# A change to a kernel

A Trainium2 kernel in Tile. Each change is traced through the code before it is run; then its result is given, and at the end why.

## The inputs

From the reference program:

~~~python
kernel_name = 'mk_xattn_ffn_d2_seqx_r8_22d154'
~~~

The reference program's inputs, by name, type and shape:

~~~text
x: float32 [32, 56, 256]
ctx_2048: float32 [32, 1500, 256]
mask_BxS2_bk0: bool [32, 1500]
L0_xattn_decay: float32 []
L0_xattn_W_in: float32 [256, 256]
L0_xattn_b_in: float32 [256]
L0_xattn_W_out: float32 [256, 256]
L0_xattn_b_out: float32 [256]
L0_xattn_gamma: float32 [256]
L0_xattn_beta: float32 [256]
L0_ffn_gate_w: float32 [16, 256]
L0_ffn_w_gate: float32 [16, 176, 256]
L0_ffn_w_up: float32 [16, 176, 256]
L0_ffn_w_down: float32 [16, 256, 176]
L1_ffn_gate_w: float32 [2, 256]
L1_ffn_w_gate: float32 [2, 1024, 256]
L1_ffn_w_up: float32 [2, 1024, 256]
L1_ffn_w_down: float32 [2, 256, 1024]
~~~

## The kernel

This version passes the check below. Parts that the changes do not touch are left out, as marked.

~~~python
from contextlib import ExitStack
import concourse.bass as bass
import concourse.tile as tile
from concourse import mybir
from concourse.masks import make_identity
from concourse._compat import with_exitstack
F32 = mybir.dt.float32
U8 = mybir.dt.uint8
BF16 = mybir.dt.bfloat16
I32 = mybir.dt.int32
AF = mybir.ActivationFunctionType
ALU = mybir.AluOpType
AX = mybir.AxisListType
ET = mybir.EngineType
PSUM = bass.MemoryType.PSUM
DRAM = bass.MemoryType.DRAM
P = 128
B, S, D, T = 32, 56, 256, 1500
KD = D // P
NP = B // 2
TOK = 2 * S
NM, JM = 3, 4
NCH = NM * JM
TS = (T - P * JM) // (NM - 1)
TD = P * JM - TS
Q = 32
NE = D // Q
CW = NCH * D
NRING, NXTRA = 5, 4
E0, F0, K0 = 16, 176, 6
E1, F1 = 2, 1024
NQ1 = 4
NU1 = E1 * NQ1
H0 = F0 // 2
W0 = 2 * KD * F0 + 2 * D
W1 = 2 * KD * (F1 // NQ1) + 2 * D
NL = B * S // P
NLP = Q // 2
NOT = 4 * P
NB0 = (B * S * K0 + E0 * (P - 1)) // P
NY1 = 3
NB1 = B * S // P + 1
WP = 2 * D + 2
EPS = 1e-5
BIG = 1e30
GONE = -3e38
JW = 3
WIN = P * JW
LATE = T - WIN
SPAN = 2048
FAR = 1 << 17
ISC = 1.0 / 16.0
@with_exitstack
def xattn_ffn_kernel(
    ctx: ExitStack,
    tc: tile.TileContext,
    x: bass.AP,
# ... lines 58 to 75 left out
):
    nc = tc.nc
    V, A, PE, G = nc.vector, nc.scalar, nc.tensor, nc.gpsimd
    const = ctx.enter_context(tc.tile_pool(name="const", bufs=1))
    small = ctx.enter_context(tc.tile_pool(name="small", bufs=4))
    at2 = ctx.enter_context(tc.tile_pool(name="at2", bufs=2))
    dram = ctx.enter_context(tc.tile_pool(name="scratch", bufs=1, space=DRAM))
    ctx.enter_context(tc.manual_schedule(engines={ET.PE, ET.DVE, ET.Activation, ET.SP}))
    xn0 = dram.tile([NP * P, D], F32, name="xn0")
    xr0 = dram.tile([NP * P, D], F32, name="xr0")
    ys0 = dram.tile([NB0 * P, D], F32, name="ys0")
    xs1 = dram.tile([NB1 * P, WP], F32, name="xs1")
    of = out.rearrange("b s d -> (b s) d")
    cxf = cx.rearrange("b t d -> (b t) d")
    ident = const.tile([P, P], F32, name="ident")
    make_identity(nc, ident)
    ones = const.tile([P, P], F32, name="ones")
    G.memset(ones, 1.0)
    before = const.tile([P, P], F32, name="before")
    G.memset(before, 1.0)
    G.affine_select(
        out=before, in_=before, compare_op=ALU.is_gt, fill=0.0,
        base=0, pattern=[[1, P]], channel_multiplier=-1,
    )
    eps = const.tile([P, 1], F32, name="eps")
    G.memset(eps, EPS)
    valid = const.tile([P, 1], F32, name="valid")
# ... lines 103 to 105 left out
    row = const.tile([P, 1], F32, name="row")
    V.tensor_reduce(row, before, AX.X, ALU.add)
    V.tensor_scalar(row, row, -1.0, float(P - 1), ALU.mult, ALU.add)
    lower = const.tile([P, 1], F32, name="lower")
    V.tensor_scalar(lower, row, 64.0, None, ALU.is_ge)
    tok = const.tile([P, 1], F32, name="tok")
    V.scalar_tensor_tensor(tok, lower, -float(64 - S), row, ALU.mult, ALU.add)
    far = const.tile([P, 1], F32, name="far")
    V.tensor_scalar(far, valid, -float(FAR), float(FAR - 1), ALU.mult, ALU.add)
    e16 = const.tile([P, E0], F32, name="e16")
    V.tensor_tensor_scan(e16, ones[:, 0:E0], ones[:, 0:E0], -1.0, ALU.mult, ALU.add)
    ids = const.tile([P, NP], F32, name="ids")
    V.tensor_scalar(ids, e16, float(P), row, ALU.mult, ALU.add)
    i128 = const.tile([1, NB1], F32, name="i128")
    V.tensor_tensor_scan(
        i128, ones[0:1, 0:NB1], ones[0:1, 0:NB1], -1.0, ALU.mult, ALU.add
    )
    V.tensor_scalar(i128, i128, float(P), None, ALU.mult)
    xr = const.tile([P, NP, D], F32, name="xr")
    G.memset(xr, 0.0)
    gw0_sb = const.tile([P, KD, E0], F32, name="gw0_sb")
    gw1_sb = const.tile([P, KD, E1], F32, name="gw1_sb")
    sel = const.tile([P, NP, E0], F32, name="sel")
    pos = const.tile([P, NP, E0], F32, name="pos")
    lvl = const.tile([P, NP, E0], F32, name="lvl")
    idx = const.tile([P, NB0], I32, name="idx")
    ei = const.tile([1, P], I32, name="ei")
    wgt = const.tile([P, NB0], F32, name="wgt")
    slot = const.tile([P, NL, E0], F32, name="slot")
    back = const.tile([P, NP, K0], I32, name="back")
    early = const.tile([P, NP, K0], I32, name="early")
    terms = const.tile([P, WIN], BF16, name="terms")
    G.memset(terms, 0.0)
    pick = const.tile([P, B], BF16, name="pick")
    V.tensor_copy(pick, ident[:, 0:B])
    mvq = const.tile([P, NP, 4], F32, name="mvq")
    starts = const.tile([1, B], I32, name="starts")
    bad = const.tile([1, 1], I32, name="bad")
    ring = const.tile([P, NRING, CW], F32, name="ring")
    slots = [ring[:, i, :].rearrange("p (j d) -> p j d", d=D) for i in range(NRING)]
    def load_ctx(b, c):
        nc.sync.dma_start(
            out=c.rearrange("p (m j) d -> p m (j d)", j=JM),
            in_=bass.AP(cx.tensor, b * T * D, [[JM * D, P], [TS * D, NM], [1, JM * D]]),
        )
    def start_of(b):
        return nc.sync.value_load(starts[0:1, b : b + 1], min_val=0, max_val=LATE)
    def window(p, h):
        j = (2 * p + h) % 4 * JW
        return slots[p // 2 if p < 8 else p // 2 + 1][:, j : j + JW, :]
    def load_window(b):
        nc.sync.dma_start(
            out=window(b // 2, b % 2).rearrange("p j d -> p (j d)"),
            in_=cxf[bass.ds(start_of(b) + b * T, WIN), :].rearrange("(p j) d -> p (j d)", j=JW),
        )
    def stats(src):
        st = small.tile([P, 6], F32, tag="st", name="st")
        mv = small.tile([P, 4], F32, tag="mv", name="mv")
        V.bn_stats(out=st, in_=src)
        V.bn_aggr(out=mv[:, 0:2], in_=st)
        return mv
    def inverse_root(dst, var):
        A.activation(dst, var, AF.Ln, bias=eps)
        A.activation(dst, dst, AF.Exp, scale=-0.5)
    def turned_rows(pool, ps, tag, xn):
        tp = ps.tile([P, 512], F32, tag=tag, name="tp")
        for k in range(KD):
            PE.transpose(tp[:, k * P : (k + 1) * P], xn[:, k * P : (k + 1) * P], ident)
        xT = pool.tile([P, KD, P], F32, tag="xT", name="xT")
        A.copy(xT.rearrange("p k c -> p (k c)"), tp[:, 0 : KD * P])
        return xT
    def loose(group, i):
        tc.declare_no_dep(i.ins, group=group, reason="no two rows have one place")
        tc.add_to_no_dep_group(group, i.ins)
    A.preload_act_table_set("natural_log_exp_and_others")
    w0p = ctx.enter_context(ExitStack())
    w0_sb = w0p.enter_context(tc.tile_pool(name="w0", bufs=1)).tile([P, E0, W0], F32, name="w0_sb")
    def load_w0_up():
        for m, w in ((0, wg0), (1, wu0)):
            for k in range(KD):
                nc.sync.dma_start(
                    out=w0_sb[:, :, (2 * k + m) * F0 : (2 * k + m + 1) * F0],
                    in_=w[:, k, :].rearrange("p (e f) -> p e f", f=F0),
                )
# ... lines 190 to 204 left out
    with tc.tile_pool(name="p1", bufs=1) as p1, tc.tile_pool(name="p3", bufs=3) as p3, tc.tile_pool(
        name="xn", bufs=4
    ) as xnp, tc.tile_pool(name="z", bufs=4) as zp, tc.tile_pool(name="p1_ps", bufs=5, space=PSUM) as ps, tc.tile_pool(
        name="p1_acc", bufs=2, space=PSUM
    ) as psa, tc.tile_pool(name="p1_own", bufs=1, space=PSUM) as pso, ExitStack() as p1x:
        kd = p1.tile([1, 4], F32, name="kd")
# ... lines 211 to 221 left out
        pw0 = p0.enter_context(tc.tile_pool(name="p0", bufs=1))
        win_sb = pw0.tile([P, KD, D], F32, name="win_sb")
        wout_sb = pw0.tile([P, KD, D], F32, name="wout_sb")
        bin_sb = p1.tile([P, KD], F32, name="bin_sb")
        bout_sb = p1.tile([1, D], F32, name="bout_sb")
        gam = p1.tile([P, D], F32, name="gam")
        bet = p1.tile([P, D], F32, name="bet")
# ... lines 229 to 253 left out
        ccol = p1.tile([P, NCH], F32, name="ccol")
        cz = p1.tile([P, NCH, Q + 1], F32, name="cz")
        G.memset(cz, 0.0)
        cr = ps.tile([P, 512], F32, tag="ps", name="cr")
# ... lines 258 to 265 left out
        cf = ps.tile([P, 512], F32, tag="ps", name="cf")
# ... lines 267 to 273 left out
        sel2 = p1.tile([P, Q], F32, name="sel2")
        V.tensor_reduce(sel2, ident.rearrange("p (g b) -> p b g", b=Q), AX.X, ALU.add)
        pend = {}
        def keep(p, **t):
            pend.setdefault(p, {}).update(t)
        def count_in(b):
            p, h = divmod(b, 2)
            if h == 0:
                keep(p, acc=psa.tile([P, 512], F32, tag="acc", name="acc"))
# ... lines 283 to 296 left out
        wiT = pw0.tile([P, KD, D], F32, name="wiT")
        for e in range(KD):
            wp = ps.tile([P, 512], F32, tag="ps", name="wp")
# ... lines 300 to 304 left out
        wc = p1.tile([P, KD, D], F32, name="wc")
        for k in range(KD):
            wp = ps.tile([P, 512], F32, tag="ps", name="wp")
# ... lines 308 to 313 left out
        cs = p1.tile([P, 2], F32, name="cs")
        V.tensor_reduce(cs[:, 0:1], cz[:, :, 1], AX.X, ALU.add)
        cp = ps.tile([P, 512], F32, tag="ps", name="cp")
        PE.matmul(cp[:, 0:1], lhsT=ones, rhs=cs[:, 0:1], start=True, stop=True)
        V.tensor_copy(cs[:, 1:2], cp[:, 0:1])
        bcol = p1.tile([P, KD], F32, name="bcol")
        V.tensor_scalar(bcol, bin_sb, cs[:, 1:2], 1.0 / T, ALU.mult, ALU.mult)
        vp = ps.tile([P, 512], F32, tag="ps", name="vp")
# ... lines 322 to 327 left out
        cvec = p1.tile([1, D], F32, name="cvec")
        A.copy(cvec, vp[0:1, 0:D])
        sm = p1.tile([3, D], F32, name="sm")
        nc.gpsimd.dma_start(out=sm[2:3], in_=cvec)
        t3 = p1.tile([P, 3], F32, name="t3")
# ... lines 333 to 335 left out
        takes = p1.tile([3, P], F32, name="takes")
        tk = ps.tile([P, 512], F32, tag="ps", name="tk")
# ... lines 338 to 340 left out
        p2 = p1x.enter_context(tc.tile_pool(name="p2", bufs=1))
        ohp = p1x.enter_context(tc.tile_pool(name="oh", bufs=2))
        lev = p2.tile([P, NL, E0], F32, name="lev")
        for l in range(NL):
            G.memset(lev[:, l, :], float(l * P))
        iota = p1.tile([P, P], F32, name="iota")
        V.tensor_tensor_scan(iota, ones, ones, 0.0, ALU.mult, ALU.add)
        i99 = p2.tile([P, 2, NB0], F32, name="i99")
        V.tensor_scalar(i99[:, 0, :], iota[:, 0:NB0], -float(NOT), None, ALU.add)
        om = p2.tile([P, 4], F32, name="om")
# ... lines 351 to 361 left out
        vals = p2.tile([P, NE * P], F32, name="vals")
        vals = vals.rearrange("p (i e o l) -> p i e o l", i=2, e=E0, o=2)
        owned = pso.tile([P, 4, P], F32, name="owned")
        row1 = p2.tile([P, 1], F32, name="row1")
        V.tensor_scalar(row1, row, 1.0, None, ALU.add)
        base0 = p1.tile([P, E0], F32, name="base0")
        V.memset(base0, 0.0)
        zc = {}
        st = p1.tile([P, NP, 6], F32, name="sts")
        mva = p1.tile([P, NP, 2], F32, name="mva")
        rsa = p1.tile([P, NP], F32, name="rsa")
        def first_stats(o):
            for p in range(o, o + 4):
                V.bn_stats(out=st[:, p, :], in_=xr[:, p, :])
                V.bn_aggr(out=mva[:, p, :], in_=st[:, p, :])
            inverse_root(rsa[:, o : o + 4], mva[:, o : o + 4, 1])
        def first_rows(o):
            for p in range(o, o + 2):
                zc[p] = zp.tile([P, D], F32, tag="z", name="z")
                G.tensor_scalar(
                    zc[p], xr[:, p, :], mva[:, p, 0:1], rsa[:, p : p + 1],
                    ALU.subtract, ALU.mult,
                )
                G.tensor_tensor(xr[:, p, :], xr[:, p, :], bet, ALU.add)
        def sum_out(p):
            acc = p3.tile([P, D], F32, tag="acc", name="acc")
            A.copy(acc, pend[p]["acc"][:, 0:D])
            keep(p, acc=acc)
        def sum_in_columns(p):
            sp = ps.tile([P, 512], F32, tag="ps", name="sp")
            for k in range(KD):
                PE.matmul(
                    sp[:, 2 * k : 2 * k + 2], lhsT=pend[p]["acc"][:, k * P : (k + 1) * P],
                    rhs=sel2[:, 0:2], start=True, stop=True,
                )
            sv = p3.tile([P, KD, 2], F32, tag="sv", name="sv")
            V.tensor_scalar(
                sv.rearrange("p k h -> p (k h)"), sp[:, 0 : 2 * KD], 1.0 / T, None, ALU.mult
            )
            keep(p, sv=sv)
        def projected(p):
            sT = ps.tile([P, 512], F32, tag="ps", name="sT")
            for k in range(KD):
                PE.matmul(
                    sT[0:2, 0:D], lhsT=pend[p]["sv"][:, k, :], rhs=wc[:, k, :],
                    start=(k == 0), stop=(k == KD - 1),
                )
            A.copy(sm[0:2, :], sT[0:2, 0:D])
        def to_rows(p):
            bp = ps.tile([P, 512], F32, tag="ps", name="bp")
            PE.matmul(bp[:, 0:D], lhsT=takes, rhs=sm, start=True, stop=True)
            keep(p, bp=bp)
        def first_norm(p):
            V.tensor_tensor(zc[p], zc[p], pend[p]["bp"][:, 0:D], ALU.add)
            mv = stats(zc[p])
            inverse_root(mv[:, 2:3], mv[:, 1:2])
            keep(p, mv=mv)
        def residual(p):
            mv = pend[p]["mv"]
            V.scalar_tensor_tensor(zc[p], zc[p], mv[:, 0:1], gam, ALU.subtract, ALU.mult)
            V.scalar_tensor_tensor(
                xr[:, p, :], zc[p], mv[:, 2:3], xr[:, p, :], ALU.mult, ALU.add
            )
            keep(p, mv=stats(xr[:, p, :]))
        def second_root(p):
            mv = pend[p]["mv"]
            inverse_root(mv[:, 2:3], mv[:, 1:2])
        def second_norm(p):
            mv = pend[p]["mv"]
            xn = xnp.tile([P, D], F32, tag="xn", name="xn")
            (V if p == NP - 1 else G).tensor_scalar(
                xn, xr[:, p, :], mv[:, 0:1], mv[:, 2:3], ALU.subtract, ALU.mult
            )
            keep(p, xn=xn)
        def away(p):
            nc.sync.dma_start(out=xn0[p * P : (p + 1) * P, :], in_=pend[p]["xn"])
        def turned(p):
            keep(p, xT=turned_rows(p3, ps, "ps", pend[p]["xn"]))
        def gate(p):
            lp = ps.tile([P, 512], F32, tag="ps", name="lp")
            for k in range(KD):
                PE.matmul(
                    lp[:, 0:E0], lhsT=pend[p]["xT"][:, k, :], rhs=gw0_sb[:, k, :],
                    start=(k == 0), stop=(k == KD - 1),
                )
            keep(p, lp=lp)
        def best(p):
            lg = lgs[p % 2]
            A.copy(lg[:, 0:E0], pend[p]["lp"][:, 0:E0])
            m8 = small.tile([P, 8], F32, tag="m8", name="m8")
            V.max(out=m8, in_=lg[:, 0:E0])
            nm = small.tile([P, 2], F32, tag="nm8", name="nm")
            V.tensor_scalar(nm[:, 0:1], m8[:, 0:1], -1.0, None, ALU.mult)
            V.memset(m8[:, K0:8], -BIG)
            rp = small.tile([P, E0 + 2], F32, tag="rp", name="rp")
            V.match_replace(out=rp, in_to_replace=m8, in_values=lg, imm_value=GONE)
            V.tensor_scalar(sel[:, p, :], rp[:, 0:E0], 0.5 * GONE, valid, ALU.is_lt, ALU.mult)
            pr = small.tile([P, E0], F32, tag="pr", name="pr")
            A.activation(pr, lg[:, 0:E0], AF.Exp, bias=nm[:, 0:1], accum_out=nm[:, 1:2])
            keep(p, nm=nm, pr=pr)
        def ranks(p):
            rk = ps.tile([P, 512], F32, tag="ps", name="rk")
            PE.matmul(rk[:, 0:E0], lhsT=before, rhs=sel[:, p, :], start=True, stop=True)
            PE.matmul(rk[:, E0 : 2 * E0], lhsT=ones, rhs=sel[:, p, :], start=True, stop=True)
            keep(p, rk=rk)
        def counted(p):
            rk = pend[p]["rk"]
            V.tensor_tensor(pos[:, p, :], rk[:, 0:E0], base0, ALU.add)
            V.tensor_tensor(base0, base0, rk[:, E0 : 2 * E0], ALU.add)
        def places(p):
            nm, pr = pend[p]["nm"], pend[p]["pr"]
            qi = small.tile([P, E0], I32, tag="qi", name="qi")
# ... lines 474 to 476 left out
            off = small.tile([P, E0], F32, tag="off", name="off")
# ... lines 478 to 493 left out
        def ones_at(p, h):
            off = pend[p]["off"][:, NE * h : NE * h + NE]
            oh = ohp.tile([P, NE, P], F32, tag="oh", name="oh")
            n = NE // 2 if h and p < NP - 1 else NE
            V.tensor_tensor(
                oh[:, 0:n], iota.unsqueeze(1).to_broadcast([P, n, P]),
                off[:, 0:n].unsqueeze(2).to_broadcast([P, n, P]), ALU.is_equal,
            )
            for i in range(n, NE):
                G.tensor_scalar(oh[:, i, :], iota, off[:, i : i + 1], None, ALU.is_equal)
            pend[p].setdefault("hots", []).append(oh)
        def busy(n):
            for _ in range(n):
                d = psa.tile([P, 512], F32, tag="acc", name="d")
                PE.matmul(
                    d, lhsT=ident, rhs=slots[B % NRING][:, 0:2, :].rearrange("p j d -> p (j d)"),
                    start=True, stop=True,
                )
        def sorted_in(p, h=None):
            t = pend[p]
            for e in range(E0) if h is None else range(NE * h, NE * h + NE):
                c, g = divmod(e, 4)
                PE.matmul(
                    owned[Q * g : Q * g + Q, c, :],
                    lhsT=vals[:, p % 2, e].rearrange("p o l -> p (o l)"),
                    rhs=t["hots"][e // NE][:, e % NE, :],
                    start=(p == 0 and c == 0), stop=(p == NP - 1 and c == 3),
                )
        lgs = [p1.tile([P, E0 + 2], F32, name=f"lg{i}") for i in range(2)]
        for lg in lgs:
# ... lines 524 to 555 left out
        def some_pieces(n):
            for _ in range(n):
                if pieces:
                    pieces.pop(0)()
# ... lines 560 to 625 left out
        real = p2.tile([P, NL, E0], F32, name="real")
# ... lines 627 to 638 left out
        bp = ps.tile([P, 512], F32, tag="ps", name="bp")
# ... lines 640 to 649 left out
        blk = p2.tile([P, 4], F32, name="blk")
# ... lines 651 to 661 left out
        bl = ps.tile([P, 512], F32, tag="ps", name="bl")
# ... lines 663 to 668 left out
        ex = p2.tile([P, 1], F32, name="ex")
        of_level = p2.tile([P, NL, E0], F32, name="of_level")
# ... lines 671 to 676 left out
        ep = ps.tile([P, 512], F32, tag="ps", name="ep")
# ... lines 678 to 682 left out
    def expert_blocks(nb, nq, f, w, ei, wk, ptr, pgu, pht, py, rows_of, done, ahead, wgt=None, side=None, xT0=None):
# ... lines 684 to 688 left out
        xT, at, hs, hT, y = {}, {}, {}, {}, {}
        def gate_up(i, u):
# ... lines 691 to 694 left out
            gu = pgu.tile([P, 512], F32, tag="gu", name="gu")
# ... lines 696 to 701 left out
            sg = wk.tile([P, fp], F32, tag="sg", name="sg")
            A.activation(sg, gu[:, 0:fp], AF.Silu)
            hs[i, u] = wk.tile([P, fp], F32, tag="hs", name="hs")
# ... lines 705 to 709 left out
        def turn(i, u):
            tp = pht.tile([P, 512], F32, tag="ht", name="tp")
            a = hs.pop((i, u))
            for c in range(2):
                PE.transpose(tp[0:h, c * P : (c + 1) * P], a[:, c * h : (c + 1) * h], ident)
            hT[i, u] = wk.tile([h, 2 * P], F32, tag="hT", name="hT")
            V.tensor_copy(hT[i, u], tp[0:h, 0 : 2 * P])
        def down(i, u):
            if u == 0:
                y[i] = py.tile([P, 512], F32, tag="y", name="y")
            a = hT.pop((i, u))
            for c in range(2):
                PE.matmul(
                    y[i][:, 0:D], lhsT=a[:, c * P : (c + 1) * P],
                    rhs=w[0:h, bass.ds(at[i] + (u * piece + doff + c * D), D)],
                    start=(u == 0 and c == 0), stop=(u == nq - 1 and c == 1),
                )
            if u == nq - 1:
                done(i, y.pop(i))
# ... lines 729 to 733 left out
        for t in range(len(units) + 2):
            if t < len(units):
                gate_up(*units[t])
            if 0 <= t - 1 < len(units):
                turn(*units[t - 1])
            if t < len(units) and units[t][1] == nq // 2 and units[t][0] + 1 < nb:
                i = units[t][0] + 1
                if i + ahead - 1 < nb:
                    xb[i + ahead - 1] = rows_of(i + ahead - 1)
                xT[i] = turned_rows(wk, ptr, "tr", xb.pop(i))
            if t >= 2:
                down(*units[t - 2])
            if side:
                side(t)
    def levels_of(p):
        return (TOK * (p + 1) - 1) // P + 1
    def blocks_by(p):
        rows = -(-TOK * (p + 1) * K0 * 7 // (E0 * 6))
        return E0 * (-(-rows // P))
    soon = [p for p in range(NP) if blocks_by(p) <= NB0 - E0]
    NS = len(soon)
    NR = 10
    def result(pool, p, k, n, at):
        g = pool.tile([P, D], F32, tag="g", name="g")
        G.indirect_dma_start(
            out=g, out_offset=None, in_=ys0[0 : n * P, :],
            in_offset=bass.IndirectOffsetOnAxis(ap=at[:, p, k : k + 1], axis=0),
        )
        return g
    def stats_into(mv, src):
        st = small.tile([P, 6], F32, tag="st", name="st")
        V.bn_stats(out=st, in_=src)
        V.bn_aggr(out=mv[:, 0:2], in_=st)
    def roots_by_steps(mv, n=1):
        m, v, y, r = (mv[..., i] if n > 1 else mv[:, i : i + 1] for i in range(4))
        i = y.bitcast(I32)
        yield lambda: V.tensor_scalar(v, v, EPS, None, ALU.add)
        yield lambda: V.tensor_scalar(i, v.bitcast(I32), 1, None, ALU.logical_shift_right)
        yield lambda: V.tensor_scalar(i, i, -1.0, float(0x5F3759DF), ALU.mult, ALU.add)
        c = small.tile([P, NP], F32, tag="nw", name="c")[:, 0:n]
        for _ in range(3):
            yield lambda: V.tensor_tensor(c, y, y, ALU.mult)
            yield lambda: V.tensor_tensor(c, c, v, ALU.mult)
            yield lambda: V.tensor_scalar(c, c, -0.5, 1.5, ALU.mult, ALU.add)
            yield lambda: V.tensor_tensor(y, y, c, ALU.mult)
        yield lambda: V.scalar_tensor_tensor(r, m, -1.0, y, ALU.mult, ALU.mult)
    def roots_of(a, b):
        inverse_root(mvq[:, a:b, 2], mvq[:, a:b, 1])
        V.scalar_tensor_tensor(
            mvq[:, a:b, 3], mvq[:, a:b, 0], -1.0, mvq[:, a:b, 2], ALU.mult, ALU.mult
        )
    def normed(dst, src, mv):
        A.activation(dst, src, AF.Identity, bias=mv[:, 3:4], scale=mv[:, 2:3])
    def query_rows(p, pool):
        xn = pool.tile([P, D], F32, tag="xq_n", bufs=2, name="xn")
        normed(xn, xr[:, p, :], mvq[:, p])
        return xn
    def queries(p, pool, ps, tag, xn):
        tp = ps.tile([P, 512], F32, tag=tag, name="tp")
        for k in range(KD):
            PE.transpose(tp[:, k * P : (k + 1) * P], xn[:, k * P : (k + 1) * P], ident)
        xqs[p] = pool.tile([P, KD, P], F32, tag="xq", bufs=2, name="xq")
        A.activation(
            xqs[p].rearrange("p k c -> p (k c)"), tp[:, 0:D], AF.Copy, scale=ISC
        )
    def turn(p, i, ps, tag, on):
        h, k = divmod(i, KD)
        tp = ps.tile([P, 512], F32, tag=tag, name="tp")
        for j in range(JW):
            PE.transpose(
                tp[:, j * P : (j + 1) * P], window(p, h)[:, j, k * P : (k + 1) * P], ident
            )
        on(cTs[p][:, h, k, :], tp[:, 0:WIN])
# ... lines 807 to 810 left out
    gd = at2.tile([P, D], F32, bufs=1, name="gd")
    toks = at2.tile([P, NP], F32, bufs=1, name="toks")
    far1 = at2.tile([P, 1], F32, bufs=1, name="far1")
    with tc.manual_schedule(
        engines={ET.PE, ET.DVE, ET.Activation, ET.SP, ET.Pool}
    ), tc.tile_pool(name="f0", bufs=3) as wk, tc.tile_pool(name="f0r", bufs=1) as rt, tc.tile_pool(
        name="f0x", bufs=8
    ) as xbp, tc.tile_pool(name="res0", bufs=6) as resp, tc.tile_pool(
        name="f0_tr", bufs=2, space=PSUM
    ) as ptr, tc.tile_pool(name="f0_gu", bufs=2, space=PSUM) as pgu, tc.tile_pool(
        name="f0_ht", bufs=2, space=PSUM
    ) as pht, tc.tile_pool(name="f0_y", bufs=2, space=PSUM) as py:
        zrow = rt.tile([P, WP], F32, name="zrow")
        G.memset(zrow, 0.0)
        G.memset(zrow[:, WP - 1 : WP], float(FAR))
        def rows_of(i):
            xb = xbp.tile([P, D], F32, tag="xb", name="xb")
            G.indirect_dma_start(
                out=xb, out_offset=None, in_=xn0,
                in_offset=bass.IndirectOffsetOnAxis(ap=idx[:, i : i + 1], axis=0),
            )
            return xb
        def done(i, y):
            yb = wk.tile([P, D], F32, tag="yb", name="yb")
            A.copy(yb, y[:, 0:D])
            nc.sync.dma_start(out=ys0[i * P : (i + 1) * P, :], in_=yb)
        ra = rt.tile([P, NP, E0], F32, name="ra")
        rt1 = rt.tile([P, NP, E0], F32, name="rt1")
        t8s = rt.tile([P, NP, 8], F32, name="t8s")
        def ways(a, b):
            n = b - a
            q = slice(a, b)
            def over(t):
                return t.unsqueeze(1).to_broadcast([P, n, E0])
            for l in range(levels_of(b - 1)):
                yield lambda l=l: V.scalar_tensor_tensor(
                    rt1[:, q] if l else ra[:, q], lvl[:, q], float(l), over(slot[:, l, :]),
                    ALU.is_equal, ALU.mult,
                )
                if l:
                    yield lambda: V.tensor_tensor(ra[:, q], ra[:, q], rt1[:, q], ALU.add)
            yield lambda: V.tensor_tensor(ra[:, q], ra[:, q], lvl[:, q], ALU.subtract)
            yield lambda: V.scalar_tensor_tensor(
                ra[:, q], ra[:, q], float(P), pos[:, q], ALU.mult, ALU.add
            )
            yield lambda: V.scalar_tensor_tensor(
                ra[:, q], ra[:, q], 1.0 - P, sel[:, q], ALU.add, ALU.mult
            )
            for p in range(a, b):
                yield lambda p=p: V.max(out=t8s[:, p, :], in_=ra[:, p, :])
            yield lambda: V.tensor_scalar(
                t8s[:, q, 0:K0], t8s[:, q, 0:K0], -1.0, 0.0, ALU.add, ALU.max
            )
            yield lambda: V.tensor_copy(back[:, q], t8s[:, q, 0:K0])
            for n_ in sorted({blocks_by(p) for p in soon if a <= p < b}):
                ps_ = [p for p in soon if a <= p < b and blocks_by(p) == n_]
                yield lambda g=slice(ps_[0], ps_[-1] + 1), n_=n_: V.tensor_scalar(
                    early[:, g], t8s[:, g, 0:K0], float(n_ * P - 1), None, ALU.min
                )
        ways_ = [f for a, b in ((0, 4), (4, NP)) for f in ways(a, b)]
        steps = {}
        xns = {}
        gcol = rt.tile([P, KD], F32, name="gcol")
        wrow = rt.tile([B, WIN], U8, name="wrow")
        def for_second_sort():
            V.tensor_tensor(gcol, gw1_sb[:, :, 0], gw1_sb[:, :, 1], ALU.subtract)
            gdp = ptr.tile([P, 512], F32, tag="tr", name="gdp")
            for k in range(KD):
                PE.matmul(
                    gdp[:, k * P : (k + 1) * P], lhsT=gcol[:, k : k + 1].to_broadcast([P, P]),
                    rhs=ident, start=True, stop=True,
                )
            V.tensor_copy(gd, gdp[:, 0:D])
            V.tensor_scalar(toks, e16, float(TOK), tok, ALU.mult, ALU.add)
            V.tensor_scalar(far1, far, 1.0, None, ALU.add)
        def late_or_bad():
            V.tensor_tensor(
                t8s[:, 0:NS, 0:K0], t8s[:, 0:NS, 0:K0], early[:, 0:NS], ALU.subtract
            )
            V.tensor_reduce(gcol[:, 0:1], t8s[:, 0:NS, 0:K0], AX.XY, ALU.max)
            lp = ptr.tile([P, 512], F32, tag="tr", name="lp")
            PE.transpose(lp[0:1, 0:P], gcol[:, 0:1], ident)
            V.tensor_reduce(t8s[0:1, 0, 0:1], lp[0:1, 0:P], AX.X, ALU.max)
            V.tensor_scalar(bad, t8s[0:1, 0, 0:1], 0.0, bad, ALU.is_gt, ALU.max)
        todo = [(blocks_by(p) + 4, p, k) for p in soon for k in range(K0)]
        sums = []
        def summed(t, n):
            for _ in range(n):
                if sums and sums[0][0] <= t:
                    _, p, k, g = sums.pop(0)
                    V.tensor_tensor(xr[:, p, :], xr[:, p, :], g, ALU.add)
                    if k == K0 - 1:
                        stats_into(mvq[:, p], xr[:, p, :])
                        if p < 2:
                            steps[p] = list(roots_by_steps(mvq[:, p]))
                            xns[t + 8] = p
        def side(t):
            if t == NB0 - 4:
                for_second_sort()
            if t == NB0 - 5:
# ... lines 911 to 929 left out
            if 60 <= t < 68:
                p, i = divmod(t - 60, 4)
                if i == 0:
                    cTs[p] = cpool[:, p]
                turn(p, i, ptr, "tr", V.tensor_copy if i % 2 else A.copy)
            if t % 3 == 0 and 0 < t - 3 * NRING <= NB1:
                j = t - 3 * NRING
                nc.sync.dma_start(
                    out=xs1.rearrange("(p j) d -> p j d", j=NB1)[:, j - 3 : j, :],
                    in_=zrow.unsqueeze(1).to_broadcast([P, 3, WP]),
                )
            summed(t, 2)
            for _ in range(1 if t < NB0 - 8 else 2):
                if todo and todo[0][0] <= t:
                    _, p, k = todo.pop(0)
                    sums.append((t + 3, p, k, result(resp, p, k, blocks_by(p), early)))
            if t == NB0 - 9:
                steps[NR] = list(roots_by_steps(mvq[:, 2:NR], NR - 2))
# ... lines 948 to 951 left out
            if t in xns:
                p = xns[t]
                xns[t] = query_rows(p, rt)
                queries(p, at2, ptr, "tr", xns[t])
        expert_blocks(
            NB0, 1, F0, w0_sb.rearrange("p e w -> p (e w)"), ei,
            wk, ptr, pgu, pht, py, rows_of, done, 7, wgt, side,
        )
        assert not ways_ and not todo and not sums and not steps[NR]
    w0p.close()
    w1_sb = ring[:, 0:4, :].rearrange("p s (u w) -> p (s u) w", w=W1)
    fq = F1 // NQ1
    def load_w1():
        for m, w in ((0, wg1), (1, wu1)):
            for k in range(KD):
                nc.sync.dma_start(
                    out=w1_sb[:, :, (2 * k + m) * fq : (2 * k + m + 1) * fq],
                    in_=w[:, k, :].rearrange("p (e f) -> p e f", f=fq),
                )
        nc.sync.dma_start(
            out=w1_sb[:, :, 2 * KD * fq : W1].rearrange("p e (c d) -> p e c d", d=D),
            in_=wd1.rearrange("p (e c) d -> p e c d", c=2),
        )
    so = ctx.enter_context(tc.tile_pool(name="so", bufs=1))
    payp = ctx.enter_context(tc.tile_pool(name="pay", bufs=9))
    with tc.manual_schedule(
        engines={ET.PE, ET.DVE, ET.Activation, ET.SP, ET.Pool}
    ), tc.tile_pool(name="at", bufs=2) as at, tc.tile_pool(name="ex", bufs=1) as ex, tc.tile_pool(name="at_x", bufs=4, space=PSUM) as px, tc.tile_pool(
        name="at_sc", bufs=1, space=PSUM
    ) as psc, tc.tile_pool(name="at_pt", bufs=2, space=PSUM) as ppt, tc.tile_pool(
        name="at_o", bufs=1, space=PSUM
    ) as po:
        for i in range(NXTRA):
            slots.append(ex.tile([P, NCH, D], F32, name=f"extra{i}"))
        A.preload_act_table_set("natural_log_exp_and_others")
        gap = so.tile([1, 1], F32, name="gap")
        for b in range(B // 2, B):
            load_window(b)
        def scores(p):
            sps = psc.tile([P, 512], F32, tag="sp", name="sp")
# ... lines 992 to 1006 left out
        def highest(sps):
            nb = small.tile([P, 4], F32, tag="nb", name="nb")
            V.tensor_reduce(nb[:, 0:1], sps[:, 0:WIN], AX.X, ALU.max, negate=True)
            return nb
        def softmax(sps, nb):
            sc = at.tile([P, WIN], F32, tag="sc", name="sc")
            A.activation(sc, sps[:, 0:WIN], AF.Exp, bias=nb[:, 0:1], accum_out=nb[:, 1:2])
            return sc
        def inverse(nb):
            V.reciprocal(nb[:, 1:2], nb[:, 1:2])
            V.scalar_tensor_tensor(
                nb[:, 2:3], nb[:, 0:1], 0.5 * BIG, nb[:, 1:2], ALU.is_lt, ALU.mult
            )
        def turned(sc):
            pT = at.tile([P, JW, P], F32, tag="pT", name="pT")
            tp = ppt.tile([P, 512], F32, tag="pt", name="tp")
            for j in range(JW):
                PE.transpose(tp[:, j * P : (j + 1) * P], sc[:, j * P : (j + 1) * P], ident)
            A.copy(pT.rearrange("p j c -> p (j c)"), tp[:, 0:WIN])
            return pT
        def attend(p, pT):
            op = po.tile([P, 512], F32, tag="op", name="op")
            for j in range(JW):
                for h in range(2):
                    PE.matmul(
                        op[64 * h : 64 * h + 64, 0:D],
                        lhsT=pT[:, j, 64 * h : 64 * h + 64], rhs=window(p, h)[:, j, :],
                        start=(j == 0), stop=(j == JW - 1),
                    )
            return op
        GP = 4
        dd = so.tile([P, NP], F32, name="dd")
        cum = so.tile([P, GP + 1, E1], F32, name="cum")
        G.memset(cum, 0.0)
        pay = {}
        def sort_rows(p, op, nb):
            pay[p] = payp.tile([P, WP], F32, tag="pay", name="pay")
            V.scalar_tensor_tensor(
                pay[p][:, D : 2 * D], op[:, 0:D], nb[:, 2:3], xr[:, p, :], ALU.mult, ALU.add
            )
            G.tensor_copy(pay[p][:, WP - 1 : WP], toks[:, p : p + 1])
            return stats(pay[p][:, D : 2 * D])
        def sort_root(mv):
            inverse_root(mv[:, 2:3], mv[:, 1:2])
        def sort_norm(p, mv):
            V.tensor_scalar(
                pay[p][:, 0:D], pay[p][:, D : 2 * D], mv[:, 0:1], mv[:, 2:3],
                ALU.subtract, ALU.mult,
            )
        def sort_gate(p):
            gx = so.tile([P, D], F32, tag="gx", name="gx")
            V.scalar_tensor_tensor(
                gx, pay[p][:, 0:D], 1.0, gd, ALU.mult, ALU.mult, accum_out=dd[:, p : p + 1]
            )
        def sort_four(o, exp=True):
            d = dd[:, o : o + GP]
            s = small.tile([P, GP, E1], F32, tag="s1", name="s1")
            V.tensor_scalar(s[:, :, 0], d, 0.0, valid, ALU.is_ge, ALU.mult)
            V.tensor_scalar(s[:, :, 1], s[:, :, 0], valid, None, ALU.subtract)
            w = small.tile([P, GP], F32, tag="w1", name="w1")
# ... lines 1067 to 1079 left out
        def sort_rank(s, ps, tag):
            rk = ps.tile([P, 512], F32, tag=tag, name="rk")
            PE.matmul(
                rk[:, 0 : GP * E1], lhsT=before, rhs=s.rearrange("p q e -> p (q e)"),
                start=True, stop=False,
            )
            PE.matmul(
                rk[:, 0 : GP * E1], lhsT=ones,
                rhs=cum[:, 0:GP, :].rearrange("p q e -> p (q e)"), start=False, stop=True,
            )
            return rk
        def sort_place(o, s, rk):
            u = small.tile([P, GP], F32, tag="u1", name="u1")
            V.tensor_scalar(u, s[:, :, 1], -float(NB1 * P - 1), far1, ALU.mult, ALU.add)
            t = small.tile([P, GP, E1], F32, tag="t1", name="t1")
# ... lines 1095 to 1098 left out
            to = small.tile([P, GP], I32, tag="to1", name="to1")
# ... lines 1100 to 1108 left out
        e1i = so.tile([1, NB1], I32, name="e1i")
        idx1 = so.tile([P, NB1], I32, name="idx1")
        blk1 = so.tile([P, NB1], F32, name="blk1")
        fr = so.tile([P, 3], F32, name="fr")
        xb1 = {}
        def order_of_blocks():
            n0 = ppt.tile([P, 512], F32, tag="pt", name="n0")
# ... lines 1116 to 1135 left out
        def experts_of_rest(ps, tag):
            n0 = ps.tile([P, 512], F32, tag=tag, name="n0")
            PE.matmul(n0[0:1, 0:1], lhsT=ones[:, 0:1], rhs=cum[:, 0, 0:1], start=True, stop=True)
            V.tensor_copy(fr[0:1, 0:1], n0[0:1, 0:1])
            late = blk1[0:1, NY1:NB1]
            V.tensor_scalar(late, late, float(P), fr[0:1, 0:1], ALU.mult, ALU.is_ge)
            V.tensor_scalar(e1i[:, NY1:NB1], late, float(NQ1 * W1), None, ALU.mult)
        def rows_of1(i, pool, tag):
            xb1[i] = pool.tile([P, WP], F32, tag=tag, name="xb1")
            g = G.indirect_dma_start(
                out=xb1[i], out_offset=None, in_=xs1,
                in_offset=bass.IndirectOffsetOnAxis(ap=idx1[:, i : i + 1], axis=0),
            )
            if i < NY1:
                tc.add_to_no_dep_group("xs1", g.ins)
        def apart():
            G.memset(gap, 0.0)
        def added(p, k):
            G.indirect_dma_start(
                out=xr[:, p, :], out_offset=None, in_=ys0[0 : NB0 * P, :],
                in_offset=bass.IndirectOffsetOnAxis(ap=back[:, p, k : k + 1], axis=0),
                compute_op=ALU.add,
            )
        todo = [(p, k) for k in range(K0) for p in range(NS, NP)]
        mvs, four = {}, []
        held = None
        for p in range(NP + 1):
# ... lines 1163 to 1166 left out
            if p + 2 < NP:
                xn = query_rows(p + 2, at)
            if p - 2 in mvs:
                if p < NP:
# ... lines 1171 to 1191 left out
            if p + 2 < NP:
                queries(p + 2, at, px, "x", xn)
                cTs[p + 2] = at.tile([P, 2, KD, WIN], F32, tag="cT", name="cT")
# ... lines 1195 to 1222 left out
    with tc.tile_pool(name="f1", bufs=3) as wk, tc.tile_pool(
        name="f1_tr", bufs=2, space=PSUM
    ) as ptr, tc.tile_pool(name="f1_gu", bufs=2, space=PSUM) as pgu, tc.tile_pool(
        name="f1_ht", bufs=2, space=PSUM
    ) as pht, tc.tile_pool(name="f1_y", bufs=2, space=PSUM) as py:
# ... lines 1228 to 1245 left out
        def done1(i, y):
            xb = xb1.pop(i)
            ti = wk.tile([P, 1], I32, tag="ti", name="ti")
            V.tensor_copy(ti, xb[:, WP - 1 : WP])
            ob = wk.tile([P, D], F32, tag="ob", name="ob")
            V.scalar_tensor_tensor(
                ob, y[:, 0:D], xb[:, 2 * D : 2 * D + 1], xb[:, D : 2 * D], ALU.mult, ALU.add
            )
            loose("out", G.indirect_dma_start(
                out=of, out_offset=bass.IndirectOffsetOnAxis(ap=ti[:, 0:1], axis=0),
                in_=ob, in_offset=None, bounds_check=B * S - 1, oob_is_err=False,
            ))
        expert_blocks(
            NB1, NQ1, F1, w1_sb.rearrange("p e w -> p (e w)"), e1i,
            wk, ptr, pgu, pht, py, lambda i: xb1[i][:, 0:D], done1, 1, None, side1, xT1,
        )
    with tc.If(nc.values_load(bad[0:1, 0:1], min_val=0, max_val=1)), tc.tile_pool(
        name="g", bufs=2
    ) as gp, tc.tile_pool(name="g1", bufs=1) as g1, tc.tile_pool(
        name="g_tr", bufs=2, space=PSUM
    ) as ptr, tc.tile_pool(name="g_gu", bufs=2, space=PSUM) as pgu, tc.tile_pool(
        name="g_y", bufs=1, space=PSUM
    ) as py:
        def normal(src):
            mv = stats(src)
            inverse_root(mv[:, 2:3], mv[:, 1:2])
            xn = gp.tile([P, D], F32, tag="xn", name="xn")
            V.tensor_scalar(xn, src, mv[:, 0:1], mv[:, 2:3], ALU.subtract, ALU.mult)
            return xn
        for p in range(NP):
            mu = g1.tile([P, T], U8, tag="mu", name="mu")
            nc.sync.dma_start(
                out=mu, in_=bass.AP(mask.tensor, 2 * p * T, [[T, 2], [0, 64], [1, T]])
            )
            nc.sync.dma_start(out=xr[:, p, :], in_=xr0[p * P : (p + 1) * P, :])
            for k in range(K0):
                g_ = result(gp, p, k, NB0, back)
                V.tensor_tensor(xr[:, p, :], xr[:, p, :], g_, ALU.add)
            xT = turned_rows(gp, ptr, "tr", normal(xr[:, p, :]))
            sc = g1.tile([P, T], F32, tag="sc", name="sc")
            mf = g1.tile([P, T], F32, tag="mf", name="mf")
            V.tensor_scalar(mf, mu, BIG, -BIG, ALU.mult, ALU.add)
            rows = [(c, min(P, T - c * P)) for c in range(NCH)]
            cs = []
            for h in range(2):
                c_ = g1.tile([P, NCH, D], F32, tag=f"c{h}", name="c_")
                full = T // P
                nc.sync.dma_start(
                    out=c_[:, 0:full, :],
                    in_=cx[2 * p + h, 0 : full * P, :].rearrange("(c r) d -> r c d", r=P),
                )
                nc.sync.dma_start(
                    out=c_[0 : T - full * P, full, :], in_=cx[2 * p + h, full * P : T, :]
                )
                cs.append(c_)
                for c, n in rows:
                    tp = ptr.tile([P, 512], F32, tag="tr", name="tp")
# ... lines 1303 to 1306 left out
                    kT = gp.tile([P, KD, P], F32, tag="kT", name="kT")
                    for k in range(KD):
                        A.copy(kT[:, k, 0:n], tp[:, k * P : k * P + n])
                    sp = pgu.tile([P, 512], F32, tag="gu", name="sp")
# ... lines 1311 to 1319 left out
            mx = small.tile([P, 5], F32, tag="mx", name="mx")
            nb = small.tile([P, 3], F32, tag="nb", name="nb")
# ... lines 1322 to 1328 left out
            op = py.tile([P, 512], F32, tag="op", name="op")
            for c, n in rows:
                tp = ptr.tile([P, 512], F32, tag="tr", name="tp")
                PE.transpose(tp[0:n, 0:P], sc[:, c * P : c * P + n], ident)
                pT = gp.tile([P, P], F32, tag="pT", name="pT")
# ... lines 1334 to 1340 left out
            x2 = gp.tile([P, D], F32, tag="x2", name="x2")
            V.scalar_tensor_tensor(x2, op[:, 0:D], nb[:, 2:3], xr[:, p, :], ALU.mult, ALU.add)
            xn = normal(x2)
            gx = gp.tile([P, D], F32, tag="gx", name="gx")
            ch = small.tile([P, 4], F32, tag="ch", name="ch")
# ... lines 1346 to 1355 left out
            y = py.tile([P, 512], F32, tag="y", name="y")
            for u in range(NU1):
                gu = pgu.tile([P, 512], F32, tag="gu", name="gu")
# ... lines 1359 to 1363 left out
                sg = gp.tile([P, fq], F32, tag="sg", name="sg")
# ... lines 1365 to 1369 left out
                tp = ptr.tile([P, 512], F32, tag="tr", name="tp")
                for c in range(2):
                    PE.transpose(tp[:, c * P : (c + 1) * P], sg[:, c * P : (c + 1) * P], ident)
                hT = gp.tile([P, 2 * P], F32, tag="hT", name="hT")
# ... lines 1374 to 1384 left out
def _halves(w):
    return w.reshape(KD, P, -1).transpose(1, 0, 2)
def kernel(**inputs):
# ... lines 1388 to 1391 left out
    def up(w, n):
        return _halves(w.reshape(n, D).T)
    def down(w, n):
        return w.transpose(0, 2, 1).reshape(n // P, P, D).transpose(1, 0, 2)
# ... lines 1396 to 1417 left out
    for name, v in feeds:
        v = np.ascontiguousarray(v)
        arrays[f"in_{name}"] = v
        args.append(
            nc.dram_tensor(
# ... lines 1423 to 1425 left out
    args.append(nc.dram_tensor("out_0", (B, S, D), F32, kind="ExternalOutput").ap())
# ... lines 1427 to 1431 left out
~~~

## The check

Each version is built for the chip and then run in the instruction-level simulator with its race detector on. The run must end, and the outputs must be finite and agree with the reference within bounds. A version can fail by a data race, a semaphore race, a deadlock, NaN or inf, wrong values, a read of memory that it has not written, or a refusal by the build. The simulator fills memory that was never written with NaN and refuses most reads of bytes that still belong to an earlier tile. Tile gives a tile its slot at its first write; tiles of one tag take their slots in the order in which the code first writes them, while other ready work may be reordered; a deadlock over slots is found when the kernel is built.

## Change 1, to the kernel above

~~~diff
--- before.py
+++ after.py
@@ -37,7 +37,8 @@
 NL = B * S // P
 NLP = Q // 2
 NOT = 4 * P
-NB0 = (B * S * K0 + E0 * (P - 1)) // P
+NBW = (B * S * K0 + E0 * (P - 1)) // P
+NB0 = NBW - E0 // 4
 NY1 = 3
 NB1 = B * S // P + 1
 WP = 2 * D + 2
@@ -83,7 +84,7 @@
     ctx.enter_context(tc.manual_schedule(engines={ET.PE, ET.DVE, ET.Activation, ET.SP}))
     xn0 = dram.tile([NP * P, D], F32, name="xn0")
     xr0 = dram.tile([NP * P, D], F32, name="xr0")
-    ys0 = dram.tile([NB0 * P, D], F32, name="ys0")
+    ys0 = dram.tile([NBW * P, D], F32, name="ys0")
     xs1 = dram.tile([NB1 * P, WP], F32, name="xs1")
     of = out.rearrange("b s d -> (b s) d")
     cxf = cx.rearrange("b t d -> (b t) d")
@@ -750,7 +751,7 @@
     def blocks_by(p):
         rows = -(-TOK * (p + 1) * K0 * 7 // (E0 * 6))
         return E0 * (-(-rows // P))
-    soon = [p for p in range(NP) if blocks_by(p) <= NB0 - E0]
+    soon = [p for p in range(NP) if blocks_by(p) <= NB0 - 12]
     NS = len(soon)
     NR = 10
     def result(pool, p, k, n, at):
@@ -831,7 +832,7 @@
             )
             return xb
         def done(i, y):
-            yb = wk.tile([P, D], F32, tag="yb", name="yb")
+            yb = xbp.tile([P, D], F32, tag="yb", bufs=8, name="yb")
             A.copy(yb, y[:, 0:D])
             nc.sync.dma_start(out=ys0[i * P : (i + 1) * P, :], in_=yb)
         ra = rt.tile([P, NP, E0], F32, name="ra")
@@ -892,6 +893,9 @@
             PE.transpose(lp[0:1, 0:P], gcol[:, 0:1], ident)
             V.tensor_reduce(t8s[0:1, 0, 0:1], lp[0:1, 0:P], AX.X, ALU.max)
             V.tensor_scalar(bad, t8s[0:1, 0, 0:1], 0.0, bad, ALU.is_gt, ALU.max)
+            V.tensor_scalar(
+                bad, slot[0:1, NL - 1, E0 - 1 : E0], float(NB0), bad, ALU.is_gt, ALU.max
+            )
         todo = [(blocks_by(p) + 4, p, k) for p in soon for k in range(K0)]
         sums = []
         def summed(t, n):
@@ -939,7 +943,7 @@
                     in_=zrow.unsqueeze(1).to_broadcast([P, 3, WP]),
                 )
             summed(t, 2)
-            for _ in range(1 if t < NB0 - 8 else 2):
+            for _ in range(1 if t < NB0 - 11 else 2):
                 if todo and todo[0][0] <= t:
                     _, p, k = todo.pop(0)
                     sums.append((t + 3, p, k, result(resp, p, k, blocks_by(p), early)))
@@ -1152,7 +1156,7 @@
             G.memset(gap, 0.0)
         def added(p, k):
             G.indirect_dma_start(
-                out=xr[:, p, :], out_offset=None, in_=ys0[0 : NB0 * P, :],
+                out=xr[:, p, :], out_offset=None, in_=ys0[0 : NBW * P, :],
                 in_offset=bass.IndirectOffsetOnAxis(ap=back[:, p, k : k + 1], axis=0),
                 compute_op=ALU.add,
             )
@@ -1259,9 +1263,75 @@
             NB1, NQ1, F1, w1_sb.rearrange("p e w -> p (e w)"), e1i,
             wk, ptr, pgu, pht, py, lambda i: xb1[i][:, 0:D], done1, 1, None, side1, xT1,
         )
-    with tc.If(nc.values_load(bad[0:1, 0:1], min_val=0, max_val=1)), tc.tile_pool(
-        name="g", bufs=2
-    ) as gp, tc.tile_pool(name="g1", bufs=1) as g1, tc.tile_pool(
+    general = ctx.enter_context(tc.If(nc.values_load(bad[0:1, 0:1], min_val=0, max_val=1)))
+    with tc.tile_pool(name="d", bufs=2) as dp, tc.tile_pool(name="d1", bufs=1) as d1, tc.tile_pool(
+        name="d_tr", bufs=2, space=PSUM
+    ) as ptr, tc.tile_pool(name="d_gu", bufs=2, space=PSUM) as pgu, tc.tile_pool(
+        name="d_ht", bufs=2, space=PSUM
+    ) as pht, tc.tile_pool(name="d_y", bufs=2, space=PSUM) as py:
+        xTs = d1.tile([P, NP, KD, P], F32, name="xTs")
+        cw = d1.tile([P, NP, E0], F32, name="cw")
+        for p in range(NP):
+            nc.sync.dma_start(out=xr[:, p, :], in_=xr0[p * P : (p + 1) * P, :])
+            xn = dp.tile([P, D], F32, tag="xn", name="xn")
+            nc.sync.dma_start(out=xn, in_=xn0[p * P : (p + 1) * P, :])
+            tp = ptr.tile([P, 512], F32, tag="tr", name="tp")
+            for k in range(KD):
+                PE.transpose(tp[:, k * P : (k + 1) * P], xn[:, k * P : (k + 1) * P], ident)
+            A.copy(xTs[:, p].rearrange("p k c -> p (k c)"), tp[:, 0:D])
+            lp = ptr.tile([P, 512], F32, tag="tr", name="lp")
+            for k in range(KD):
+                PE.matmul(
+                    lp[:, 0:E0], lhsT=xTs[:, p, k, :], rhs=gw0_sb[:, k, :],
+                    start=(k == 0), stop=(k == KD - 1),
+                )
+            lg = dp.tile([P, E0], F32, tag="lg", name="lg")
+            A.copy(lg, lp[:, 0:E0])
+            nm = small.tile([P, 2], F32, tag="nm8", name="nm")
+            V.tensor_reduce(nm[:, 0:1], lg, AX.X, ALU.max, negate=True)
+            A.activation(lg, lg, AF.Exp, bias=nm[:, 0:1], accum_out=nm[:, 1:2])
+            V.reciprocal(nm[:, 1:2], nm[:, 1:2])
+            V.scalar_tensor_tensor(cw[:, p, :], lg, nm[:, 1:2], sel[:, p, :], ALU.mult, ALU.mult)
+        for e in range(E0):
+            wu = dp.tile([P, KD, 2, F0], F32, tag="wu", name="wu")
+            for m, w in ((0, wg0), (1, wu0)):
+                nc.sync.dma_start(out=wu[:, :, m, :], in_=w[:, :, e * F0 : (e + 1) * F0])
+            wd = dp.tile([H0, 2, D], F32, tag="wd", name="wd")
+            for c in range(2):
+                r = 0
+                while r < H0:
+                    f = e * F0 + c * H0 + r
+                    n = min(H0 - r, P - f % P)
+                    nc.sync.dma_start(
+                        out=wd[r : r + n, c, :], in_=wd0[f % P : f % P + n, f // P, :]
+                    )
+                    r += n
+            for p in range(NP):
+                gu = pgu.tile([P, 512], F32, tag="gu", name="gu")
+                for k in range(KD):
+                    PE.matmul(
+                        gu[:, 0 : 2 * F0], lhsT=xTs[:, p, k, :],
+                        rhs=wu[:, k].rearrange("p m f -> p (m f)"),
+                        start=(k == 0), stop=(k == KD - 1),
+                    )
+                sg = dp.tile([P, F0], F32, tag="sg", name="sg")
+                A.activation(sg, gu[:, 0:F0], AF.Silu)
+                V.tensor_tensor(sg, sg, gu[:, F0 : 2 * F0], ALU.mult)
+                tp = pht.tile([P, 512], F32, tag="ht", name="tp")
+                for c in range(2):
+                    PE.transpose(tp[0:H0, c * P : (c + 1) * P], sg[:, c * H0 : (c + 1) * H0], ident)
+                hT = dp.tile([H0, 2 * P], F32, tag="hT", name="hT")
+                A.copy(hT, tp[0:H0, 0 : 2 * P])
+                y = py.tile([P, 512], F32, tag="y", name="y")
+                for c in range(2):
+                    PE.matmul(
+                        y[:, 0:D], lhsT=hT[:, c * P : (c + 1) * P], rhs=wd[:, c, :],
+                        start=(c == 0), stop=(c == 1),
+                    )
+                V.scalar_tensor_tensor(
+                    xr[:, p, :], y[:, 0:D], cw[:, p, e : e + 1], xr[:, p, :], ALU.mult, ALU.add
+                )
+    with tc.tile_pool(name="g", bufs=2) as gp, tc.tile_pool(name="g1", bufs=1) as g1, tc.tile_pool(
         name="g_tr", bufs=2, space=PSUM
     ) as ptr, tc.tile_pool(name="g_gu", bufs=2, space=PSUM) as pgu, tc.tile_pool(
         name="g_y", bufs=1, space=PSUM
@@ -1277,10 +1347,6 @@
             nc.sync.dma_start(
                 out=mu, in_=bass.AP(mask.tensor, 2 * p * T, [[T, 2], [0, 64], [1, T]])
             )
-            nc.sync.dma_start(out=xr[:, p, :], in_=xr0[p * P : (p + 1) * P, :])
-            for k in range(K0):
-                g_ = result(gp, p, k, NB0, back)
-                V.tensor_tensor(xr[:, p, :], xr[:, p, :], g_, ALU.add)
             xT = turned_rows(gp, ptr, "tr", normal(xr[:, p, :]))
             sc = g1.tile([P, T], F32, tag="sc", name="sc")
             mf = g1.tile([P, T], F32, tag="mf", name="mf")
~~~

### Trace

1. Hunks in order.
- Constants: `NBW` = (32·56·6 + 16·127)//128 = 12784//128 = 99. `NB0` becomes 99 − 4 = 95.
- `ys0` keeps 99·128 rows.
- `soon`: the bound changes from `NB0 - E0` to `NB0 - 12`.
- `yb` moves from `wk` (3 bufs) to `xbp`, tag "yb", 8 bufs.
- `late_or_bad`: one more DVE op on `slot` and `bad`.
- `side`: the two-gather rate starts at `NB0 - 11` instead of `NB0 - 8`.
- `added`: source is `ys0[0 : NBW * P]`.
- Fallback: the `If` is held by `ctx`; new pools d, d1, d_tr, d_gu, d_ht, d_y; a dense expert pass; the six gathers from `ys0` are removed.

2. `soon`. `blocks_by(p)`: rows = ceil(112·6·7·(p+1)/96) = 49(p+1). So p=0,1 give 16 blocks; p=2..4 give 32; p=5,6 give 48; p=7..9 give 64 (392, 441, 490 rows); p=10..12 give 80; p=13 gives 96. The old bound is 99−16 = 83 and the new one is 95−12 = 83. `NS` stays 13, and 80 blocks are written before the last gathers.

3. `yb` tag. Eight slots of 1024 B instead of three of 1024 B is +5120 B. In the f0 phase, in bytes: printed const tiles about 87168 (ring 61440, xr 16384, the rest about 9344), w0 77824, at2 3168, small about 2800, wk after the change 10368, xb 8192, yb 8192, res0 6144, f0r about 7104. That is about 210960 against about 208 KiB. It fits on the printed tiles. `A.copy(yb, y)` and the store keep their form.

4. New `bad` operand. `slot[0:1, NL-1, E0-1:E0]` is [1,1] in SBUF, fp32, scalar `NB0`, second scalar `bad` int32 as in the preceding line. A compare against an immediate and a max with a [P,1] pointer at its own dtype is legal on DVE. What `slot` holds there is set in left-out lines.

5. `added` source. The main loop writes blocks 0..94; rows 95·128 and up are never written. Does a gather reach them? Only when `back` names them, which needs more than 95 blocks. The count depends on data: 10752/128 = 84 blocks if all were full, more with partial ones. With the mean of 672 rows per expert at six blocks each the total would be 96, and each expert at or below 640 rows takes one off. The printed lines do not settle this.

6. Gather schedule in `side`, run by hand. The loop's call count is `len(units) + 2` = 97, so t = 0..96. Each gather needs t ≥ `blocks_by(p) + 4`.
- p=0,1: 12 gathers at t=20..31.
- p=2..4: 18 at t=36..53.
- p=5,6: 12, allowed from 52, issued at 54..65.
- p=7..9: 18, allowed from 68. p=7 at 68..73, p=8 at 74..79, p=9 k=0..3 at 80..83. At t=84 the test `t < NB0 - 11` (84 < 84) is false, so two are issued: p=9 k=4 and k=5.
- p=10..12: 18 at two a call, t=85..93.

7. Does everything drain? `sums` entries carry t+3. The pair issued at 93 is due at 96, the last call, and `summed(t, 2)` takes two. `todo` and `sums` end empty, so those parts of the assert hold.

8. When is `mvq` complete for `roots_by_steps(mvq[:, 2:NR], NR - 2)`? NR=10, so this reads pairs 2..9. The list is made at `t == NB0 - 9`: formerly t=90, now t=86. Pair 9's statistics are written by `stats_into(mvq[:, p], xr[:, p, :])` only when k=5 is summed. In the old version p=9 k=5 was issued at t=85 and summed at 88, two calls before 90. Now it is issued at 84 and due at 87.

9. Can `summed(86, 2)` take it early? The guard `sums[0][0] <= t` is 87 <= 86, false. At t=86 only p=9 k=3 (issued at 83, due 86) is summed. So `mvq[:, 9, 0:2]` is written at side(87), one call after the list is made at side(86).

10. Are the steps run at t=86? Making the list reads no memory, since the ops are lambdas. The loop that pops them is in left-out lines 948-951, right after. The printed facts bound it: the list has 3 + 12 + 1 = 16 steps, calls 86..96 are eleven, and the assert requires `not steps[NR]`, so some calls run at least two. For p<2, `xns[t + 8] = p` uses the result after eight calls, matching two steps a call beginning at once. On that reading side(86) issues `V.tensor_scalar(v, v, EPS, ...)` and the shift of v over pairs 2..9.

11. What do those read for pair 9? `mvq` is a bufs=1 const tile with no printed memset; its printed writers before this are `stats_into` for pairs already summed and the root steps of pairs 0 and 1. `mvq[:, 9, 1]` is unwritten. DVE is a single in-order stream under the manual schedule, so the trace order of side(86) before side(87) stands. Tile by itself makes this read wait for no write traced later. Unchecked, the first add would take NaN fill; the Newton seed would be made from it; at t=87 the true variance would overwrite v, but the seed would stay wrong. Had the bytes gone unchecked, pair 9's normalised queries would still be wrong.

12. Fallback indices. e=15: f = 2640 + c·88 + r, at most 2815 < 2816; `wd0[f % P, f // P]` matches `down`. gu uses 352 columns, within one bank. Pools d_tr, d_gu, d_ht, d_y take 8 banks. d1 is about 17 KiB and d about 16 KiB, smaller than the later g1 with its two 12 KiB context tiles. `xn0`, `sel` and `gw0_sb` persist, and `xr` is reloaded before accumulation. The `If` is the last entry on `ctx`, so it leaves first.

13. Weighing. The space total is tight but fits on what is printed, and the unwritten `ys0` rows depend on data. The deadline at t=86 against statistics at t=87 follows from constants alone and occurs on every schedule, subject only to the hidden pop loop starting in the same call. The forecast is a read of unwritten `mvq[:, 9, 1]`, with NaN or wrong values as its alternative appearance.

Verdict before the run: it reads memory that it has not written, or goes out of bounds (chance of passing: 21 in 100).

### Result

The version read memory that it had not written, or went out of bounds.

~~~text
RuntimeError: Attempt to read data for sbuf tensor mvq_119 (id: 32) accessed memory that's partially uninitialized
~~~

## Trying a fix

Steps 8 to 11 found this fault: the message names `mvq`, and pair 9's statistics land in side(87) while the list over pairs 2..9 starts in side(86). The repair must have pair 9's sixth gather issued by t=83, so that it is summed at 86, before the list is made.

~~~diff
--- before.py
+++ after.py
@@ -944,5 +944,5 @@
                 )
             summed(t, 2)
-            for _ in range(1 if t < NB0 - 11 else 2):
+            for _ in range(1 if t < NB0 - 13 else 2):
                 if todo and todo[0][0] <= t:
                     _, p, k = todo.pop(0)
~~~

Two gathers a call now start at t=82: p=9 k=2 and 3 at 82, k=4 and 5 at 83, summed in side(86) ahead of the list. Pairs 10..12 go out at 84..92 and drain by 95. At most six gathers are in flight, matching the bufs of `res0`, and the sixteen root steps keep eleven calls. The main remaining risk is the partly unwritten `ys0` source of `added`, which the first fault may have hidden. Chance of passing: 77 in 100.

The patched version passed the check.

The patched version passed, though it was not run on a chip. The patch cures the fault: pair 9's statistics now come in side(86), ahead of the list. It gives up the single-gather rate at t=82 and 83. The try's "must have pair 9's sixth gather issued by t=83" is too strong: `if t == NB0 - 8` would make the list at 87, after `summed(t, 2)`. Whether the sixteen steps would then end in the ten calls left rests on the loop in the left-out lines 948-951.

## Why change 1 failed

The deciding rule comes from the code: statistics must be issued before the steps that read them, since outside loops a data wait that Tile adds by itself to a read can cover only writes already traced.

In the kernel before the change, `NB0` = 99 put the list at t=90 against statistics at t=88, and those two calls of slack protected it.

A chip would be harmed too, by the code (not run), if two steps run at t=86 as step 10 infers; the loop that runs them is left out. The seed for pair 9 would come from whatever `mvq` held. The true variance arrives at t=87 without `EPS`, and the steps go on from the wrong seed.

The trace in hindsight. The forecast was right. Steps 6, 8 and 9 decided it: issued at 84, due at 87, read at 86; the recount agrees. Step 10's conclusion that steps begin at t=86 rested on lines left out. The message names `mvq` but neither the pair nor the call; together with the pass of the patch it bears that start out, though not how many steps run in that call. The build and the full run of the patched version close step 3's tight space sum. Step 5's doubt about `ys0` rows past block 94 is settled for the checked input only: the patched version keeps that source and passed. Inputs that need more blocks were not shown.

To carry over. When a change alters a constant that sets trip numbers in a software-scheduled loop, recompute for each trip-numbered consumer the trip that issues its last producer, including queue delays such as `t + 3` and changed issue rates.
